# A change to a kernel

A Trainium2 kernel in raw Bass. Each change is traced through the code before it is run; then its result is given, and at the end why.

## The inputs

From the reference program:

~~~python
kernel_name = 'mk_adaln_attn_ffn_d2_seqx_r8_00ec2e'
~~~

The reference program's inputs, by name, type and shape:

~~~text
x: float32 [4, 256, 256]
fside_BxSxS_0: float32 [4, 256, 256]
cond_512: float32 [4, 64]
L0_cond_w: float32 [256]
L0_cond_u: float32 [256]
L0_attn_Wq: float32 [256, 256]
L0_attn_bq: float32 [256]
L0_attn_Wk: float32 [256, 256]
L0_attn_bk: float32 [256]
L0_attn_Wv: float32 [256, 256]
L0_attn_bv: float32 [256]
L0_attn_Wo: float32 [256, 256]
L0_attn_bo: float32 [256]
L0_cond2_w: float32 [256]
L0_cond2_u: float32 [256]
L0_ffn_W1: float32 [1024, 256]
L0_ffn_b1: float32 [1024]
L0_ffn_W2: float32 [256, 1024]
L0_ffn_b2: float32 [256]
L1_cond_w: float32 [256]
L1_cond_u: float32 [256]
L1_attn_Wq: float32 [256, 256]
L1_attn_Wk: float32 [256, 256]
L1_attn_Wv: float32 [256, 256]
L1_attn_Wb: float32 [256, 16]
L1_attn_bb: float32 [16]
L1_attn_Wo: float32 [256, 256]
L1_cond2_w: float32 [256]
L1_cond2_u: float32 [256]
L1_ffn_wg: float32 [256, 8]
L1_ffn_fc1_w: float32 [8, 256, 1024]
L1_ffn_fc1_b: float32 [8, 1024]
L1_ffn_fc2_w: float32 [8, 1024, 256]
L1_ffn_fc2_b: float32 [8, 256]
~~~

## The kernel

This version passes the check below. Parts that the changes do not touch are left out, as marked.

~~~python
from contextlib import ExitStack
import numpy as np
import concourse.bass as bass
from concourse import mybir
F32 = mybir.dt.float32
F32R = mybir.dt.float32r
BF16 = mybir.dt.bfloat16
I32 = mybir.dt.int32
ALU = mybir.AluOpType
ACT = mybir.ActivationFunctionType
AX = mybir.AxisListType
P = 128
B, T, D = 4, 256, 256
N = B * T
CT = D // P
H = 16
HD = D // H
HALF = HD // 2
QT = T // P
VW = HD + 1
NW = 2
NV = 3
GH = 4
NG = H // GH
GHS = (4, 2)
NGS = tuple(H // g for g in GHS)
HID = 1024
MT = HID // P
E = 8
CAP = 2 * N // E
TD = 64
NT = N // P
BLK = 32
NB = P // BLK
NS = T // BLK
HQ = 4
Q4 = H // HQ
QP = Q4 // 2
KG = 5
KP = 4
NK = 3
VB = Q4 * HD + Q4
RUNS_Q = ((0, 1), (0, 2), (1, 3), (0, 1))
RUNS_K = ((0, 2), (0, 2), (0, 1), (2, 3))
SROWS = sum(hi - lo for lo, hi in RUNS_Q) * HD
MROWS = SROWS + 2
MASKED = -1e30
NO_KEY = 1e20
TWO_BF16_ONES = float(np.array([0x3F803F80], np.uint32).view(np.float32)[0])
EXP30 = float(np.exp(np.float32(30.0)))
ROUND = 12582912.0
QMAX = 7.0
THRESHOLD = 0.05
SCORE_SCALE = 1.0 / HD ** 0.5
PRODUCTS = ((0, 0), (0, 1), (1, 0))
RINGS = {
# ... lines 57 to 71 left out
BANKS = {"big": ((0, 1, 2), (3, 4, 5)), "mid": ((0, 1), (2, 3)), "small": ((6,), (7,))}
def ring_of(step):
    if (step[0], None) in RINGS:
        return RINGS[step[0], None]
    return RINGS.get((step[0], step[1] if len(step) > 1 else None))
def group_blocks(g):
    return {0: (7,), 1: (0, 6), 2: (1, 5), 3: (2, 4), 4: (3,)}[g]
def later_blocks(g):
    return {0: (0,), 1: (1, 6), 2: (2, 5), 3: (3, 4)}[g]
def spread(chain, ahead):
    o = []
    for i, unit in enumerate(chain):
        o += [unit] + ahead[i * len(ahead) // len(chain):(i + 1) * len(ahead) // len(chain)]
    return o
def make_order():
    def groups(kind, layer, b):
        n = {"kscores": KG, "kprobs": KP}.get(kind, NGS[layer])
        return [(kind, layer, b, j) for j in range(n)]
# ... lines 90 to 114 left out
    def keys_then_queries(b):
        return [("proj", 1, b, 1), ("split", 1, b, 1), ("proj", 1, b, 0), ("split", 1, b, 0)]
    o += [("requant", 0), ("gate", 2, 0)] + keys_then_queries(0) + [("qload", 0), ("vproj", 0), ("requant", 1), ("gate", 2, 1)]
    o += keys_then_queries(1) + [("qload", 1), ("vproj", 1), ("requant", 2), ("requant", 3), ("gate", 2, 2)]
    o += groups("kscores", 1, 0) + [("kmax", 1, 0)] + groups("scores", 1, 0)[:4] + [("kdiag", 0), ("den", 0), ("blocks", 0)]
    o += groups("kprobs", 1, 0) + groups("scores", 1, 0)[4:] + [("minus", 1, 0), ("max", 1, 0)]
    o += groups("kscores", 1, 1) + [("kmax", 1, 1)] + keys_then_queries(2)
    o += groups("probs", 1, 0) + [("qload", 2), ("kdiag", 1)] + groups("kprobs", 1, 1) + [("vproj", 2)]
    def one_each(steps):
        return [[step] for step in steps]
    def queries(b):
        return one_each(groups("scores", 1, b)) + [[("minus", 1, b), ("max", 1, b)]]
    def out(b):
        return [[("oT", 1, b)], [("wo", 1, b), ("gate", 3, b)]]
    p1, p2, p3 = (one_each(groups("probs", 1, b)) for b in range(1, B))
    ahead = [queries(1) + one_each(groups("kscores", 1, 2)) + [[("kmax", 1, 2)], [("gate", 2, 3)], [("proj", 1, 3, 1), ("split", 1, 3, 1)],
                                                             [("proj", 1, 3, 0), ("split", 1, 3, 0)], [("vproj", 3)], [("kdiag", 2)]],
             [[("otr", 1, 0)]] + p1[:3] + [[("oT", 1, 0)]] + p1[3:6] + out(0)[1:] + p1[6:] + [[("qload", 3)]]
             + one_each(groups("kscores", 1, 3)) + [[("kmax", 1, 3)]] + queries(2)[:4] + [[("kdiag", 3)]] + queries(2)[4:],
             [[("otr", 1, 1)]] + p2[:3] + [[("oT", 1, 1)]] + p2[3:6] + out(1)[1:] + p2[6:] + queries(3),
             [[("otr", 1, 2)]] + p3[:3] + [[("oT", 1, 2)]] + p3[3:6] + out(2)[1:] + p3[6:]]
    for b in range(B):
        solve = [[("inverse", b)] + ([("den", b + 1), ("blocks", b + 1)] if b + 1 < B else []) + [("solve", b, 0, 0), ("solve", b, 0, 1)]]
        for s in range(1, NS):
            solve += [[(kind, b, s - (kind == "update"), half) for half in range(2)] for kind in ("update", "solve")]
        o += sum(spread(solve, ahead[b]), [])
        if b + 2 < B:
            o += groups("kprobs", 1, b + 2)[:3]
        o += [("pv", 1, b)]
        if b + 2 < B:
            o += groups("kprobs", 1, b + 2)[3:]
    o += [("otr", 1, B - 1)] + sum(out(B - 1), [])
    o += [("route",)] + [("ytok", i) for i in range(B)] + [("choice", 0), ("rank", 0), ("choice", 1), ("rank", 1)]
    o += [("xtok", i) for i in range(B)]
    o += [("wsplit", 0, 0), ("wsplit", 0, 1), ("wsplit", 1, 0), ("wsplit", 1, 1), ("dispT", 0), ("up", 0, 0), ("dispT", 1), ("hsplit", 0, 0), ("up", 0, 1)]
    for e in range(E - 2):
        o += [("hsplit", e, 1), ("wsplit", e + 2, 0), ("up", e + 1, 0), ("dispT", e + 2), ("hsplit", e + 1, 0), ("down", e),
              ("wsplit", e + 2, 1), ("up", e + 1, 1)]
    o += [("hsplit", E - 2, 1), ("up", E - 1, 0), ("hsplit", E - 1, 0), ("down", E - 2), ("up", E - 1, 1), ("hsplit", E - 1, 1),
          ("down", E - 1)]
    o += [("early", t) for t in range(NT)] + [("late", t) for t in range(NT)]
    return o
ORDER = make_order()
def lag(order):
    o, held, solving = [], [], False
    for step in order:
        chain = step[0] in ("inverse", "update", "solve", "den", "blocks")
        if step[0] == "inverse":
            solving = True
        if solving and not chain:
            if step[0:2] == ("gate", 2):
                o.append(step)
                continue
            if step[0] == "minus" or step[0] == "kscores" and step[3] == KG - 1:
                o += held + [step]
                held = []
                continue
            if ring_of(step) and any(ring_of(h) for h in held):
                o += held
                held = []
            held.append(step)
            continue
        o.append(step)
        if step[0] == "solve" and step[2] == NS - 1 or not solving:
            solving = solving and step[-1] == 0
        if step[0] in ("update", "solve") and step[-1] == 1 or not solving:
            o += held
            held = []
    return o + held
DVE_ORDER = lag(ORDER)
# ... lines 185 to 189 left out
    for step in ORDER:
# ... lines 191 to 196 left out
        before = {}
# ... lines 198 to 200 left out
        after = {}
# ... lines 202 to 208 left out
USE = count_rings()
NUMBER = {}
for _step in ORDER:
    NUMBER[_step] = sum(1 for s in NUMBER if s[0] == _step[0])
CONSTS = {"ident": P, "tri": P, "ones": P, "cos": T, "sin": CT * T, "masks": 4 * P, "rev": E,
          "trash": 2 * NT}
CONST_W = sum(CONSTS.values())
CONST_AT = {}
# ... lines 217 to 220 left out
COLS = {"w": 4 * CT, "u": 4 * CT, "bq": CT, "bk": CT, "bo": CT, "b1": MT, "b2": CT, "fb1": E * MT}
COL_W = sum(COLS.values())
COL_AT = {}
# ... lines 224 to 227 left out
PARTS_W = 2 * 2 * (CT * HID + MT * D + MT * CAP + CT * CAP)
def program(nc, d):
    with ExitStack() as ctx:
        def sem(name):
            return ctx.enter_context(nc.semaphore(name))
        words = (nc.sbuf_usable_end - nc.sbuf_base) // 4 - 16
        with nc.sbuf_tensor("arena", [P, words], F32) as arena:
            pass
        ctx.enter_context(nc.sbuf_tensor("below_parts", [P, words - PARTS_W], F32))
        psum = ctx.enter_context(nc.psum_tensor("psum", [P, 8, 512], F32))
        top = [0]
        def take(n, at=None):
            if at is None:
                at, top[0] = top[0], top[0] + n
                assert top[0] <= words, (top[0], words)
            return arena[:, at:at + n]
        def v3(ap, a):
            return ap.rearrange("p (a b) -> p a b", a=a)
# ... lines 246 to 252 left out
        QK, KQ, QK_STRICT, KQ_STRICT = range(4)
# ... lines 254 to 260 left out
        G = [v3(take(CT * N), CT) for _ in range(2)]
        wq, wk, wo = (v3(take(CT * D), CT) for _ in range(3))
        wvb_flat = take(CT * HQ * VB)
        wv = v3(wvb_flat[:, 0:CT * D], CT)
        wvb = wvb_flat.rearrange("p (c q n) -> p c q n", c=CT, q=HQ)
        wgate = v3(wvb_flat[:, 0:CT * E], CT)
        th = v3(take(CT * T), CT)
# ... lines 268 to 280 left out
        uaug = uflat[:, 0:QT * H * VW].rearrange("p (t h e) -> p t h e", t=QT, h=H)
        vz = [f[:, 0:NS * Q4 * HD].rearrange("p (s q e) -> p s q e", s=NS, q=Q4) for f in vflat]
        prob = take(H * (T + P)).rearrange("p (h t) -> p h t", h=H)
        otok = v3(take(QT * D), QT)
# ... lines 285 to 293 left out
        w1 = v3(take(CT * HID), CT)
        w2 = v3(take(MT * D), MT)
        e_end = top[0]
        top[0] = r2
        later = [[take(Q4 * (T - (s + 1) * BLK)).rearrange("p (q i) -> p q i", q=Q4) for s in range(NS - 1)]
                 for _ in range(2)]
        ublk = take(NS * Q4 * BLK).rearrange("p (s q e) -> p s q e", s=NS, q=Q4)
        diag = take(BLK * BLK)
        blkA = take(BLK * BLK)
        blkX = take(BLK * BLK)
        blkT = take(BLK * BLK // 4)
        invT = [take(BLK * BLK) for _ in range(2)]
        cT = take(BLK)
        beta = [take(NS * Q4) for _ in range(2)]
        ncc = [take(NS * Q4) for _ in range(B)]
        nbias = take(NS * Q4)
        stack["k", 2] = take(H * T // 2).bitcast(BF16).rearrange("p (h t) -> p h t", h=H)
        vz.append(take(NS * Q4 * HD).rearrange("p (s q e) -> p s q e", s=NS, q=Q4))
        zz = c_["masks"][:, 0:Q4 * HD].rearrange("p (q e) -> p q e", q=Q4)
        accn = c_["masks"][:, P:P + Q4 * BLK].rearrange("p (q e) -> p q e", q=Q4)
        top[0] = max(top[0], e_end)
        def oraw(layer, b):
            return v3(oraw0 if layer == 0 else invT[b % 2], 4)
        top_all = top[0]
        top[0] = r1
        fcw = [(v3(take(CT * HID), CT), v3(take(MT * D), MT)) for _ in range(NW)]
        b2b = v3(G[0].rearrange("p a b -> p (a b)"), E)
        ytok_flat = take(NT * D)
        ytok = v3(ytok_flat, NT)
        xtok = v3(take(NT * D), NT)
        dtok = [v3(ytok_flat[:, i * 2 * D:(i + 1) * 2 * D], 2) for i in range(2)]
        eo = [v3(ytok_flat[:, i * 2 * D:(i + 1) * 2 * D], 2) for i in range(2, 4)]
        got = [v3(fcw[0][i].rearrange("p a b -> p (a b)"), NT) for i in range(2)]
        outt = v3(fcw[1][0].rearrange("p a b -> p (a b)"), NT)
        rt = take(24 * NT * E)
        idx = take(4 * NT).bitcast(I32)
        assert top[0] <= words - PARTS_W, (top[0], words, PARTS_W, r1)
        top[0] = max(top[0], top_all)
        def parts_of(name, rows, n):
            return [[ctx.enter_context(nc.sbuf_tensor(f"{name}_{which}_parts{i}", [P, rows, n], F32R))
                     for which in ("first", "second")] for i in range(2)]
        w_parts = [parts_of("fc1", CT, HID), parts_of("fc2", MT, D)]
        h_parts = parts_of("hidden", MT, CAP)
# ... lines 337 to 341 left out
        def tern_tmp(i):
            return v3(tern_flat, (CT, MT)[i])
        def x_count(g, b):
            return (g - 1) * B + b + 1
        def stack_of(name, layer, b):
            return b % (NK if layer and name == "k" else 2)
        def stack_count(name, layer, b):
            loads = [(l, i) for l in range(layer + 1) for i in range(B) if (l, i) <= (layer, b) and (l or name != "kq")
                     and stack_of(name, l, i) == stack_of(name, layer, b)]
            return 16 * len(RUNS_Q) * len(loads)
        def row_count(name, layer, b):
            n = b // 2 + 1
            if layer and name == "q":
                n += B // 2
            return 16 * n * (1 if name == "q" else HQ)
        R = {}
        rt_at = [0]
        def ra(n):
            rt_at[0] += n
            return rt[:, rt_at[0] - n:rt_at[0]]
        for k in ("logit", "exp", "score", "score2", "t1"):
            R[k] = ra(NT * E)
        for k in ("oh", "pre"):
            R[k] = [ra(NT * E) for _ in range(2)]
        for k in ("mx", "sum", "rec"):
            R[k] = ra(NT)
        for k in ("m", "key", "gate", "pos", "valid", "slot", "tmp", "base"):
            R[k] = [ra(NT) for _ in range(2)]
        idx_s = [idx[:, s * NT:(s + 1) * NT] for s in range(2)]
        idx_g = [idx[:, (2 + s) * NT:(3 + s) * NT] for s in range(2)]
        def big(slot, bank):
            return psum[:, 3 * slot + bank, :]
        def wide(slot):
            return psum[:, 3 * slot:3 * slot + 2, :]
        def pair(slot):
            return psum[:, 2 * slot:2 * slot + 2, :]
        def two(layer, slot):
            return pair(slot) if layer else wide(slot)
        def one(layer, slot):
            return two(layer, slot)[:, 0, :]
        def heads_of(layer, slot):
            if layer:
                return (pair(slot)[:, 0, :].rearrange("p (h t) -> p h t", h=GHS[1]),
                        pair(slot)[:, 1, 0:GHS[1] * P].rearrange("p (h t) -> p h t", h=GHS[1]))
            return (wide(slot).rearrange("p a (h t) -> p (a h) t", h=2),
                    big(slot, 2).rearrange("p (h t) -> p h t", h=GH))
        def block_cols(slot, most, n):
            at = 0 if n == most else 2 * most
            return pair(slot)[:, :, at:at + 2 * n].rearrange("p a (q n) -> p a q n", q=QP)
        def score_cols(slot, g, s):
            return block_cols(slot, T - g * BLK, (s + 1) * BLK)
        def later_cols(slot, g, s):
            return block_cols(slot, T - (g + 1) * BLK, T - (s + 1) * BLK)
        def acc(half):
            return psum[:, 4 + half, :].rearrange("p (q i) -> p q i", q=QP)
        def single(slot):
            return psum[:, 6 + slot, :]
        loaded = {k: sem(f"loaded_{k}") for k in
                  ("columns", "const", "cond", "fs", "fs_rest", "x", "att0", "tern", "beta", "wv1", "att1")}
        written = {r: sem(f"{r}_psum_written") for r in BANKS}
        freed = {(r, s, e): sem(f"{r}_slot{s}_freed_by_{e}")
# ... lines 403 to 413 left out
        nbias_ready = sem("minus_max_ready")
        gate_ready = sem("gate_ready")
        tanh_ready = sem("tanh_ready")
        gated = sem("gated")
        x_ready = sem("x_ready")
        parts_ready = [sem(f"{n}_parts_ready") for n in ("q", "k")]
        stacked = {(o, p): sem(f"stacked_{o}{p}") for o in ("q", "k", "kq") for p in range(NK if o == "k" else 2)}
        parts_stored = [sem(f"{n}_parts_stored") for n in ("q", "k")]
        mparts_ready = {k: sem(f"{k}_parts_ready") for k in ("max", "kmax")}
        mrows = {(o, p): sem(f"max_rows_{o}{p}") for o in ("q", "kq") for p in range(2)}
        tern_in = sem("ternary_abs")
        tern_max = sem("ternary_max")
        tern_sum = sem("ternary_sums")
        tern_abs = sem("ternary_absolute")
        tern_cnt = sem("ternary_counts")
        w_first = sem("expert_weight_first_parts")
        w_second = [sem(f"expert_fc{i + 1}_second_parts") for i in range(2)]
        h_whole = sem("expert_hidden_activated")
        tern_ready = sem("ternary_ready")
        amax_in, amax_out = sem("quant_max_in"), sem("quant_max_out")
        blocks_ready = sem("blocks_ready")
        inv_ready = sem("inverses_ready")
        invT_ready = sem("inverses_T_ready")
        z_ready = sem("rhs_ready")
        acc_written = sem("updates_written")
        pad_ready = sem("zero_columns_ready")
        u_moved = sem("solution_moved")
        zeroed = sem("zero_rows_ready")
        disp_zero = sem("dispatch_zeroed")
        logits_exp_in, logits_exp = sem("logits_in"), sem("logits_exp")
        choice_ready = sem("choice_ready")
        rt_ready = sem("indices_ready")
        scattered = sem("scattered")
        gather_ready = sem("gather_indices_ready")
        w_loaded = [sem(f"expert_weights_{i}") for i in range(NW)]
        b2_loaded = sem("expert_bias_loaded")
        dtok_loaded = [sem(f"dispatched_{i}") for i in range(2)]
        eo_stored = [sem(f"expert_out_stored_{i}") for i in range(2)]
        gathered = [[sem(f"gathered_{k}_{t}") for t in range(NT)] for k in ("early", "late")]
        out_ready = sem("out_ready")
        stored = sem("out_stored")
        block = ctx.enter_context(nc.Block())
        HALVES = [slice(i * H // 2, (i + 1) * H // 2) for i in range(2)]
        def bt(b):
            return slice(b * T, (b + 1) * T)
        def wait_done(eng, step, by):
            ring, slot, n, before, after = USE[step]
            eng.wait_ge(freed[ring, slot, by], after[by])
        def wait_pe(eng, step):
            eng.wait_ge(written[USE[step][0]], USE[step][2] + 1)
        Z_PER_B = 2 * (NS - 1)
        def z_count(b, s, half):
            return Z_PER_B * b + 2 * (s - 1) + half + 1
        def upd_count(b, s, half):
            return Z_PER_B * b + 2 * s + half + 1
        @block.sync
        def _(sp):
            sp.dma_start(cond, d["cond"].rearrange("(o b) t -> o b t", o=1).to_broadcast([P, B, TD])).then_inc(loaded["cond"], 16)
            sp.dma_start(cols, d["columns"]).then_inc(loaded["columns"], 16)
            sp.dma_start(fsT[:, :, bt(0)], d["fsT"][:, :, bt(0)]).then_inc(loaded["fs"], 16)
            sp.dma_start(fsT[:, :, T:N], d["fsT"][:, :, T:N]).then_inc(loaded["fs_rest"], 16)
            sp.dma_start(const, d["consts"]).then_inc(loaded["const"], 16)
            sp.dma_start(xT, d["xT"]).then_inc(loaded["x"], 16)
            for w_, n_ in ((wq, "wq0"), (wk, "wk0"), (wv, "wv0"), (wo, "wo0")):
                sp.dma_start(w_, d[n_]).then_inc(loaded["att0"], 16)
            sp.dma_start(bvb, d["bv"].rearrange("(o c) -> o c", o=1).to_broadcast([P, D])).then_inc(loaded["att0"], 16)
            for hh in range(HQ):
                sp.dma_start(bbb[hh * BLK:(hh + 1) * BLK, :], d["bb"].rearrange("(h q) -> h q", h=HQ)[hh:hh + 1, :].to_broadcast(
                    [BLK, Q4])).then_inc(loaded["beta"], 16)
            sp.dma_start(w1, d["w1T"]).then_inc(loaded["tern"], 16)
            sp.dma_start(w2, d["w2T"]).then_inc(loaded["tern"], 16)
            sp.wait_ge(zeroed, 1)
            sp.dma_start(d["disp"][0:E * CAP, :].rearrange("(p a) c -> p a c", p=P),
                         zero.unsqueeze(1).to_broadcast([P, E * CAP // P, D])).then_inc(disp_zero, 16)
            def load_expert(e):
                for i in range(2):
                    if e >= NW:
                        sp.wait_ge(w_second[i], e - NW + 1)
                    sp.dma_start(fcw[e % NW][i], d[("fc1", "fc2")[i]][e]).then_inc(w_loaded[e % NW], 16)
            def load_dispatched(e):
                if e >= 2:
                    wait_pe(sp, ("dispT", e - 2))
                sp.dma_start(dtok[e % 2], d["disp"][e * CAP:(e + 1) * CAP, :].rearrange("(s p) c -> p s c", p=P)
                             ).then_inc(dtok_loaded[e % 2], 16)
            def load_stack(name, layer, b, i, runs):
                at = stack_of(name, layer, b)
                rows = d["parts"][layer * B + b, i].rearrange("a c (e h) t -> (a c e) h t", h=H)
                r = 0
                for lo, hi in runs:
                    sp.dma_start(stack[name, at][r:r + (hi - lo) * HD, :, :], rows[lo * HD:hi * HD, :, :]
                                 ).then_inc(stacked[name, at], 16)
                    r += (hi - lo) * HD
            for step in ORDER:
# ... lines 507 to 537 left out
                elif kind in ("max", "kmax"):
# ... lines 539 to 545 left out
                    else:
                        for hh in range(HQ):
                            sp.dma_start(stack[name, b % 2][SROWS:MROWS, hh * Q4:(hh + 1) * Q4, :],
                                         src[0:2 * NS * Q4, hh * BLK:(hh + 1) * BLK]).then_inc(mrows[name, b % 2], 16)
                elif kind == "wo" and step[1] == 0 and step[2] == B - 1:
                    wait_pe(sp, step)
                    sp.dma_start(wvb[:, :, :, 0:Q4 * HD], d["wv1"].rearrange("p c (h n) -> p c h n", h=HQ)).then_inc(loaded["wv1"], 16)
                    sp.dma_start(wvb[:, :, :, Q4 * HD:VB], d["wb"].rearrange("p c (h n) -> p c h n", h=HQ)).then_inc(loaded["wv1"], 16)
                elif kind == "solve" and step[3] == 1:
                    _, b, s, _ = step
                    t, r = divmod(s, NB)
                    for half in range(2):
                        wait_done(sp, ("solve", b, s, half), "dve")
                    if b and s == 0:
                        wait_pe(sp, ("pv", 1, b - 1))
                    for hh in range(HQ):
                        sp.dma_start(uaug[r * BLK:(r + 1) * BLK, t, hh * Q4:(hh + 1) * Q4, 0:HD], ublk[hh * BLK:(hh + 1) * BLK, s, :, 0:HD]
                                     ).then_inc(u_moved, 16)
                elif kind == "route":
                    sp.wait_ge(gated, NUMBER["gate", 3, B - 1] + 1)
                    for e in range(NW):
                        load_expert(e)
                    sp.dma_start(b2b, d["fb2"].rearrange("(o e) c -> o e c", o=1).to_broadcast([P, E, D])).then_inc(b2_loaded, 16)
                elif kind == "up" and step[1] == 0:
                    load_expert(NW + step[2])
# ... lines 571 to 590 left out
        def _(pe):
            def acquire(step):
                ring, slot, n, before, after = USE[step]
                for key in before:
                    pe.wait_ge(freed[key], before[key])
                return slot
            def mm(out, lhsT, rhs, start=True, stop=True):
                return nc.tensor.matmul(out, lhsT, rhs, start=start, stop=stop)
            def wrote(step, ins):
                ins.then_inc(written[USE[step][0]], 1)
            count = {}
            for step in ORDER:
# ... lines 603 to 738 left out
                elif kind == "pv":
# ... lines 740 to 744 left out
                    else:
                        pe.wait_ge(u_moved, 16 * HQ * NS * (b + 1))
                        val = uflat
                    slot = acquire(step)
# ... lines 749 to 803 left out
                elif kind == "update":
                    _, b, s, half = step
                    wait_done(pe, ("solve", b, s, half), "dve")
                    if s == 0:
                        wait_done(pe, ("kprobs", 1, b, KP - 1), "act")
                        if b == 0:
                            pe.wait_ge(pad_ready, 1)
                    for qq in range(QP):
                        q = half * QP + qq
# ... lines 813 to 818 left out
                elif kind == "solve":
                    _, b, s, half = step
                    if s == 0:
                        pe.wait_ge(invT_ready, b + 1)
                        wait_done(pe, ("vproj", b), "act")
                    else:
# ... lines 825 to 901 left out
        def _(act):
            own = [0]
            def step_(ins):
                own[0] += 1
                ins.then_inc(act_own, 1)
            def settle():
                act.wait_ge(act_own, own[0])
            def filled(step):
                wait_pe(act, step)
                return USE[step][1]
            def give_back(step, ins):
                ins.then_inc(freed[USE[step][0], USE[step][1], "act"], 1)
            A = nc.scalar.activation
            act.wait_ge(exps_ready, 1)
            A(tf[:, B:2 * B], tf[:, 0:B], ACT.Exp, scale=-1.0).then_inc(ek_ready, 1)
            act.wait_ge(loaded["columns"], 16)
            A(small[:, 0:4 * CT], col["w"], ACT.Exp).then_inc(ek_ready, 1)
            for step in ORDER:
# ... lines 920 to 1005 left out
                elif kind == "kdiag":
                    b = step[1]
                    slot = filled(step)
                    if b:
                        act.wait_ge(blocks_ready, b)
                    else:
                        act.wait_ge(gate_ready, NUMBER["weigh", 3, B - 1] + 1)
                    give_back(step, A(diag, pair(slot).rearrange("p a n -> p (a n)"), ACT.Exp))
                elif kind == "kprobs":
                    _, layer, b, g = step
                    slot = filled(step)
                    if g == 0 and b >= 2:
                        act.wait_ge(acc_written, upd_count(b - 2, NS - 2, 1))
                    for s in later_blocks(g):
                        ins = A(later[b % 2][s].rearrange("p (a q) i -> p a q i", a=2), later_cols(slot, g, s), ACT.Exp)
# ... lines 1021 to 1035 left out
                elif kind == "pv":
# ... lines 1037 to 1044 left out
                    else:
                        wait_pe(act, ("solve", b, NS - 1, 1))
                        act.wait_ge(invT_ready, b + 1)
                    give_back(step, A(oraw(layer, b), two(layer, slot).rearrange("p a (g t) -> p (a g) t", g=2), ACT.Copy))
                elif kind == "oT":
# ... lines 1050 to 1100 left out
        def _(dve):
            V = nc.vector
            own = [0]
            def st(ins):
                own[0] += 1
                ins.then_inc(dve_own, 1)
            def settle():
                dve.wait_ge(dve_own, own[0])
            def link(ins):
                st(ins)
                settle()
            def filled(step):
                wait_pe(dve, step)
                return USE[step][1]
            def give_back(step, ins):
                ins.then_inc(freed[USE[step][0], USE[step][1], "dve"], 1)
            def after_give_back(step):
                wait_done(dve, step, "dve")
            def r3(name, s=None):
                return v3(R[name] if s is None else R[name][s], NT)
            def e8(ap):
                return ap.unsqueeze(2).to_broadcast([P, NT, E])
# ... lines 1123 to 1138 left out
            for step in DVE_ORDER:
# ... lines 1140 to 1230 left out
                elif kind == "kscores":
# ... lines 1232 to 1249 left out
                    if g == KG - 1:
                        dve.wait_ge(nbias_ready, NUMBER[step] + 1)
                        V.nop().then_inc(mparts_ready["kmax"], 1)
                elif kind == "scores":
                    _, layer, b, j = step
# ... lines 1255 to 1285 left out
                elif kind == "wo":
# ... lines 1287 to 1301 left out
                    after_give_back(step)
                    V.nop().then_inc(x_ready, 1)
                elif kind == "largest":
                    i = step[1]
# ... lines 1306 to 1309 left out
                elif kind == "ternary":
# ... lines 1311 to 1319 left out
                    link(V.tensor_scalar(tmp, w_, s_[:, 36:37], None, ALU.is_gt))
                    link(V.scalar_tensor_tensor(out=tmp, in0=w_, scalar=s_[:, 37:38], in1=tmp, op0=ALU.is_lt,
                                                op1=ALU.subtract))
                    link(V.scalar_tensor_tensor(out=w_, in0=w_, scalar=1.0, in1=tmp, op0=ALU.mult, op1=ALU.mult,
                                                accum_out=s_[:, 42 + 2 * i:43 + 2 * i]))
                    V.tensor_copy(w_, tmp).then_inc(tern_cnt, 1)
                elif kind == "alpha":
                    i = step[1]
# ... lines 1328 to 1334 left out
                elif kind == "fc2":
                    _, h, c = step
                    n = NUMBER[step]
                    wait_done(dve, step, "act")
                    st(V.tensor_reduce(small[:, 60 + n:61 + n], ffn[:, c, h * 512:(h + 1) * 512], axis=AX.X,
                                       op=ALU.max, apply_absolute_value=True))
                elif kind == "quant":
                    settle()
                    V.tensor_reduce(small[:, 64:65], small[:, 60:64], axis=AX.X, op=ALU.max).then_inc(amax_in, 1)
                    dve.wait_ge(amax_out, 1)
# ... lines 1345 to 1354 left out
                elif kind == "vproj":
                    b = step[1]
                    slot = filled(step)
                    if b == 0:
                        dve.wait_ge(loaded["beta"], 16 * HQ)
                    wait_done(dve, step, "act")
                    src = pair(slot)[:, :, 0:NB * VB].rearrange("p a (s n) -> p a s n", s=NB)[:, :, :, Q4 * HD:VB]
                    dst = beta[b % 2].rearrange("p (a s q) -> p a s q", a=2, q=Q4)
                    for a in range(2):
                        ins = V.tensor_tensor(dst[:, a], src[:, a], bbb.unsqueeze(1).to_broadcast([P, NB, Q4]), ALU.add)
                        if a:
                            give_back(step, ins)
                        else:
                            st(ins)
                    settle()
                    after_give_back(step)
                elif kind == "den":
                    b = step[1]
                    wait_done(dve, ("kscores", 1, b, KG - 1), "act")
                    link(V.tensor_scalar_max(ncc[b], ncc[b], 1e-20))
                    link(V.reciprocal(ncc[b], ncc[b]))
                    link(V.scalar_tensor_tensor(out=ncc[b], in0=ncc[b], scalar=-1.0, in1=beta[b % 2], op0=ALU.mult,
                                                op1=ALU.mult))
                elif kind == "blocks":
                    b = step[1]
                    if b:
                        dve.wait_ge(inv_ready, b)
                    wait_done(dve, ("kdiag", b), "act")
                    st(V.transpose(cT, ncc[b]))
                    st(V.transpose(blkA.rearrange("p (i j) -> p i j", i=BLK), diag.rearrange("p (n i) -> p i n", i=BLK)))
                    settle()
                    V.nop().then_inc(blocks_ready, 1)
                elif kind == "inverse":
                    b = step[1]
                    dve.wait_ge(inv_ready, b + 1)
                    if b >= 2:
                        wait_pe(dve, ("otr", 1, b - 2))
                    V.transpose(invT[b % 2].rearrange("p (n i) -> p i n", i=BLK),
                                blkX.rearrange("p (i j) -> p i j", i=BLK)).then_inc(invT_ready, 1)
                    dve.wait_ge(invT_ready, b + 1)
                elif kind == "update":
                    _, b, s, half = step
                    qs = slice(half * QP, (half + 1) * QP)
                    dve.wait_ge(acc_written, upd_count(b, s, half))
                    link(V.transpose(accn[:, qs], acc(half)[:, :, (s + 1) * BLK:(s + 2) * BLK]))
                    for q in range(half * QP, (half + 1) * QP):
                        n = (s + 1) * Q4 + q
                        ins = V.scalar_tensor_tensor(out=zz[:, q], in0=accn[:, q, 0:HD], scalar=ncc[b][:, n:n + 1],
                                                     in1=vz[b][:, s + 1, q], op0=ALU.mult, op1=ALU.add)
                        if q % QP:
                            ins.then_inc(z_ready, 1)
                        else:
                            st(ins)
                elif kind == "solve":
                    _, b, s, half = step
                    slot = filled(step)
                    if b and s == 0:
                        dve.wait_ge(u_moved, 16 * HQ * NS * b)
                    give_back(step, V.tensor_copy(ublk[:, s, half * QP:(half + 1) * QP, 0:HD],
                                                  single(slot)[:, 0:QP * HD].rearrange("p (q e) -> p q e", q=QP)))
                elif kind == "route":
                    slot = filled(step)
                    lg = v3(single(slot)[:, 0:NT * E], NT)
                    link(V.reduce_max(R["mx"], lg, AX.X))
                    give_back(step, V.tensor_tensor(r3("logit"), lg, e8(R["mx"]), ALU.subtract))
                    after_give_back(step)
                    V.nop().then_inc(logits_exp_in, 1)
                    dve.wait_ge(logits_exp, 1)
                    link(V.reduce_sum(R["sum"], r3("exp"), AX.X))
                    link(V.reciprocal(R["rec"], R["sum"]))
                    link(V.tensor_tensor(r3("score"), r3("exp"), e8(R["rec"]), ALU.mult))
                elif kind == "choice":
                    s = step[1]
                    revb = c_["rev"].unsqueeze(1).to_broadcast([P, NT, E])
                    cur = r3("score" if s == 0 else "score2")
                    oh, pre = r3("oh", s), r3("pre", s)
                    if s == 0:
                        link(V.memset(pre[:, 0], 0.0))
                    else:
# ... lines 1434 to 1440 left out
                    for t in range(1, NT):
                        link(V.tensor_tensor(pre[:, t], pre[:, t - 1], oh[:, t - 1], ALU.add))
                    V.nop().then_inc(choice_ready, 1)
                    if s == 0:
                        st(V.tensor_tensor(r3("pre", 1)[:, 0], pre[:, NT - 1], oh[:, NT - 1], ALU.add))
                elif kind == "rank":
                    s = step[1]
                    slot = filled(step)
                    pos, key, tmp = R["pos"][s], R["key"][s], R["tmp"][s]
                    tr = c_["trash"][:, s * NT:(s + 1) * NT]
                    give_back(step, V.tensor_tensor(R["t1"], single(slot)[:, 0:NT * E], R["oh"][s], ALU.mult))
                    after_give_back(step)
                    st(V.tensor_scalar(R["base"][s], key, -float(CAP), float(E * CAP - 1), ALU.mult, ALU.add))
                    link(V.reduce_sum(pos, r3("t1"), AX.X))
                    st(V.tensor_scalar(R["valid"][s], pos, float(CAP), None, ALU.is_le))
                    link(V.tensor_tensor(R["slot"][s], R["base"][s], pos, ALU.add))
                    link(V.tensor_tensor(tmp, R["slot"][s], tr, ALU.subtract))
                    link(V.tensor_tensor(tmp, tmp, R["valid"][s], ALU.mult))
                    link(V.tensor_tensor(tmp, tmp, tr, ALU.add))
                    V.tensor_copy(idx_s[s], tmp).then_inc(rt_ready, 1)
                    if s == 1:
                        dve.wait_ge(rt_ready, 2)
                        link(V.tensor_tensor(R["tmp"][0], R["m"][0], R["m"][1], ALU.add))
                        link(V.tensor_scalar_max(R["tmp"][0], R["tmp"][0], 1e-9))
                        link(V.reciprocal(R["tmp"][1], R["tmp"][0]))
                        for i in range(2):
                            link(V.tensor_tensor(R["gate"][i], R["m"][i], R["tmp"][1], ALU.mult))
                            st(V.tensor_tensor(R["gate"][i], R["gate"][i], R["valid"][i], ALU.mult))
                            link(V.tensor_tensor(R["slot"][i], R["slot"][i], R["valid"][i], ALU.mult))
                        first, last, swap, gap = R["key"][0], R["key"][1], R["pos"][0], R["pos"][1]
                        st(V.tensor_tensor(first, R["slot"][0], R["slot"][1], ALU.min))
                        st(V.tensor_tensor(last, R["slot"][0], R["slot"][1], ALU.max))
                        st(V.tensor_tensor(swap, R["slot"][0], R["slot"][1], ALU.is_gt))
# ... lines 1474 to 1528 left out
        def _(pool):
            own = [0]
            def link(ins):
                own[0] += 1
                ins.then_inc(pool_own, 1)
                pool.wait_ge(pool_own, own[0])
            RED = bass.bass_isa.ReduceOp
            G_ = nc.gpsimd
            def ones_rows(layer):
                for par in range(NK if layer else 2):
                    two = stack["k", par][SROWS:MROWS, :, :].rearrange("p h t -> p (h t)").bitcast(F32)
                    G_.memset(two, TWO_BF16_ONES).then_inc(ones_ready, 1)
                    pool.wait_ge(ones_ready, 2 * layer + par + 1)
            G_.memset(zero, 0.0).then_inc(zeroed, 1)
            pool.wait_ge(zeroed, 1)
            ones_rows(0)
            for flat in vflat + [uflat]:
                G_.memset(flat, 1.0).then_inc(aug_ready, 1)
            for step in ORDER:
                kind = step[0]
                if kind == "largest":
                    i = step[1]
                    pool.wait_ge(tern_in, i + 1)
                    G_.partition_all_reduce(small[:, 34 + i:35 + i], small[:, 32 + i:33 + i], P, RED.max
                                            ).then_inc(tern_max, 1)
                    pool.wait_ge(tern_max, i + 1)
                elif kind == "ternary":
                    i = step[1]
                    pool.wait_ge(tern_cnt, i + 1)
                    pool.wait_ge(tern_abs, i + 1)
                    G_.partition_all_reduce(small[:, 46 + 4 * i:48 + 4 * i], small[:, 42 + 2 * i:44 + 2 * i], P, RED.add
                                            ).then_inc(tern_sum, 1)
                    pool.wait_ge(tern_sum, i + 1)
                elif kind == "quant":
                    pool.wait_ge(amax_in, 1)
                    G_.partition_all_reduce(small[:, 65:66], small[:, 64:65], P, RED.max).then_inc(amax_out, 1)
                    pool.wait_ge(amax_out, 1)
                elif kind == "qload" and step[1] == 0:
                    wait_done(pool, ("fc2", 1, CT - 1), "act")
                    pool.wait_ge(parts_ready[0], B + 1)
                    ones_rows(1)
                    pool.wait_ge(gate_ready, NUMBER["weigh", 3, B - 1] + 1)
                    G_.memset(ublk, 0.0).then_inc(pad_ready, 1)
                elif kind == "wo" and step[1] == 0 and step[2] == B - 1:
                    wait_pe(pool, step)
                    for w_, n_ in ((wq, "wq1"), (wk, "wk1"), (wo, "wo1")):
                        G_.dma_start(w_, d[n_]).then_inc(loaded["att1"], 16)
                elif kind == "route":
                    wait_pe(pool, ("vproj", B - 1))
                    G_.dma_start(wgate, d["wg"]).then_inc(loaded["att1"], 16)
                elif kind == "blocks":
                    b = step[1]
                    pool.wait_ge(blocks_ready, b + 1)
                    if b:
                        pool.wait_ge(invT_ready, b)
                    A3 = blkA.rearrange("p (i j) -> p i j", i=BLK)
                    X3 = blkX.rearrange("p (i j) -> p i j", i=BLK)
                    link(G_.tensor_tensor(A3, A3, cT.unsqueeze(2).to_broadcast([P, BLK, BLK]), ALU.mult))
                    link(G_.memset(blkX, 0.0))
                    link(G_.affine_select(out=X3, in_=X3, compare_op=ALU.not_equal, fill=1.0, base=0,
                                          pattern=[[1, BLK], [-1, BLK]], channel_multiplier=0))
                    for k in range(BLK - 1):
                        rows, w = BLK - 1 - k, k + 1
                        tmp = blkT[:, 0:rows * w].rearrange("p (i j) -> p i j", i=rows)
                        link(G_.tensor_tensor(tmp, A3[:, k + 1:BLK, k:k + 1].to_broadcast([P, rows, w]),
                                              X3[:, k:k + 1, 0:w].to_broadcast([P, rows, w]), ALU.mult))
                        ins = G_.tensor_tensor(X3[:, k + 1:BLK, 0:w], X3[:, k + 1:BLK, 0:w], tmp, ALU.add)
                        if k < BLK - 2:
                            link(ins)
                        else:
                            ins.then_inc(inv_ready, 1)
                            pool.wait_ge(inv_ready, b + 1)
                elif kind == "wsplit" and step[2] == 1 and step[1] >= 2:
                    _, e, i = step
                    pool.wait_ge(w_second[1], e)
                    pool.wait_ge(w_first, NUMBER[step] + 1)
                    first, second = w_parts[1][e % 2]
                    G_.tensor_tensor(second[:], fcw[e % NW][1], first[:].bitcast(F32), ALU.subtract).then_inc(w_second[1], 1)
                elif kind == "dispT" and step[1] == 0:
                    wait_done(pool, ("ytok", B - 1), "act")
                    pool.wait_ge(disp_zero, 16)
                    for s in range(2):
                        pool.wait_ge(rt_ready, s + 1)
                        for t in range(NT):
                            G_.indirect_dma_start(out=d["disp"], out_offset=bass.IndirectOffsetOnAxis(
                                ap=idx_s[s][:, t:t + 1], axis=0), in_=ytok[:, t, :], in_offset=None
                            ).then_inc(scattered, 16)
                elif kind in ("early", "late"):
                    t = step[1]
                    i = ("early", "late").index(kind)
                    if t == 0:
                        pool.wait_ge(gather_ready, 2)
                        pool.wait_ge(eo_stored[0], 16 * (E // 2))
                        pool.wait_ge(eo_stored[1], 16 * (E // 2 - 1 + i))
                        pool.wait_ge(w_second[0], E)
                        pool.wait_ge(w_second[1], E)
                    G_.indirect_dma_start(out=got[i][:, t, :], out_offset=None,
                                          in_=d["eo"] if i else d["eo"][0:(E - 1) * CAP, :],
                                          in_offset=bass.IndirectOffsetOnAxis(ap=idx_g[i][:, t:t + 1], axis=0)
                                          ).then_inc(gathered[i][t], 16)
def _tables():
# ... lines 1630 to 1641 left out
    out["rev"] = np.tile(E - np.arange(E), (P, 1))
    out["trash"] = E * CAP + np.arange(2 * NT)[None, :] * P + p[:, None]
    return np.concatenate([np.asarray(out[k], np.float32) for k in CONSTS], axis=1)
def _rows(a):
    return np.ascontiguousarray(a.reshape(-1, P, a.shape[-1]).transpose(1, 0, 2))
def _col(a):
    return a.reshape(-1, P).T
def kernel(**inputs):
# ... lines 1650 to 1657 left out
    arrays = {
        "consts": _tables(), "columns": np.ascontiguousarray(np.concatenate(cols, axis=1)), "cond": a["cond_512"],
        "fsT": _rows(a["fside_BxSxS_0"].reshape(N, D).T), "xT": _rows(a["x"].reshape(N, D).T),
        "bv": a["L0_attn_bv"], "bb": a["L1_attn_bb"], "wb": _rows(a["L1_attn_Wb"]), "wg": _rows(a["L1_ffn_wg"]),
# ... lines 1662 to 1670 left out
    for name, arr in arrays.items():
        arrays[name] = np.ascontiguousarray(arr)
        d[name] = nc.dram_tensor(name, arr.shape, mybir.dt.from_np(arr.dtype), kind="ExternalInput").ap()
    d["parts"] = nc.dram_tensor("parts", (2 * B, 2, 3, CT, P, T), BF16, kind="Internal").ap()
    d["disp"] = nc.dram_tensor("dispatched", (E * CAP + 2 * N, D), F32, kind="Internal").ap()
    d["eo"] = nc.dram_tensor("expert_rows", (E * CAP, D), F32, kind="Internal").ap()
    d["out"] = nc.dram_tensor("out", (N, D), F32, kind="ExternalOutput").ap()
# ... lines 1678 to 1681 left out
~~~

## The check

Each version is built for the chip and then run in the instruction-level simulator with its race detector on. The run must end, and the outputs must be finite and agree with the reference within bounds. A version can fail by a data race, a semaphore race, a deadlock, NaN or inf, wrong values, a read of memory that it has not written, or a refusal by the build. The simulator fills memory that was never written with NaN and refuses most reads of bytes that still belong to an earlier tile.

## Change 1, to the kernel above

~~~diff
--- before.py
+++ after.py
@@ -134,10 +134,13 @@
              [[("otr", 1, 1)]] + p2[:3] + [[("oT", 1, 1)]] + p2[3:6] + out(1)[1:] + p2[6:] + queries(3),
              [[("otr", 1, 2)]] + p3[:3] + [[("oT", 1, 2)]] + p3[3:6] + out(2)[1:] + p3[6:]]
     for b in range(B):
+        if b == 0:
+            o += [("column", 0, k) for k in range(BLK - 1)]
         solve = [[("inverse", b)] + ([("den", b + 1), ("blocks", b + 1)] if b + 1 < B else []) + [("solve", b, 0, 0), ("solve", b, 0, 1)]]
         for s in range(1, NS):
             solve += [[(kind, b, s - (kind == "update"), half) for half in range(2)] for kind in ("update", "solve")]
-        o += sum(spread(solve, ahead[b]), [])
+        columns = one_each(("column", b + 1, k) for k in range(BLK - 1)) if b + 1 < B else []
+        o += sum(spread(spread(solve, ahead[b]), columns), [])
         if b + 2 < B:
             o += groups("kprobs", 1, b + 2)[:3]
         o += [("pv", 1, b)]
@@ -312,6 +315,7 @@
         zz = c_["masks"][:, 0:Q4 * HD].rearrange("p (q e) -> p q e", q=Q4)
         accn = c_["masks"][:, P:P + Q4 * BLK].rearrange("p (q e) -> p q e", q=Q4)
         top[0] = max(top[0], e_end)
+        A3, X3 = (f.rearrange("p (i j) -> p i j", i=BLK) for f in (blkA, blkX))
         def oraw(layer, b):
             return v3(oraw0 if layer == 0 else invT[b % 2], 4)
         top_all = top[0]
@@ -432,7 +436,6 @@
         tern_ready = sem("ternary_ready")
         amax_in, amax_out = sem("quant_max_in"), sem("quant_max_out")
         blocks_ready = sem("blocks_ready")
-        inv_ready = sem("inverses_ready")
         invT_ready = sem("inverses_T_ready")
         z_ready = sem("rhs_ready")
         acc_written = sem("updates_written")
@@ -1377,16 +1380,23 @@
                                                 op1=ALU.mult))
                 elif kind == "blocks":
                     b = step[1]
-                    if b:
-                        dve.wait_ge(inv_ready, b)
                     wait_done(dve, ("kdiag", b), "act")
-                    st(V.transpose(cT, ncc[b]))
-                    st(V.transpose(blkA.rearrange("p (i j) -> p i j", i=BLK), diag.rearrange("p (n i) -> p i n", i=BLK)))
-                    settle()
-                    V.nop().then_inc(blocks_ready, 1)
+                    st(V.memset(blkX, 0.0))
+                    link(V.transpose(cT, ncc[b]))
+                    V.transpose(blkA.rearrange("p (i j) -> p i j", i=BLK), diag.rearrange("p (n i) -> p i n", i=BLK)
+                                ).then_inc(blocks_ready, 1)
+                    dve.wait_ge(blocks_ready, b + 1)
+                    st(V.memset(blkX[:, 0:BLK * BLK:BLK + 1], 1.0))
+                    link(V.tensor_tensor(A3, A3, cT.unsqueeze(2).to_broadcast([P, BLK, BLK]), ALU.mult))
+                elif kind == "column":
+                    k = step[2]
+                    rows, w = BLK - 1 - k, k + 1
+                    tmp = blkT[:, 0:rows * w].rearrange("p (i j) -> p i j", i=rows)
+                    link(V.tensor_tensor(tmp, A3[:, k + 1:BLK, k:k + 1].to_broadcast([P, rows, w]),
+                                         X3[:, k:k + 1, 0:w].to_broadcast([P, rows, w]), ALU.mult))
+                    link(V.tensor_tensor(X3[:, k + 1:BLK, 0:w], X3[:, k + 1:BLK, 0:w], tmp, ALU.add))
                 elif kind == "inverse":
                     b = step[1]
-                    dve.wait_ge(inv_ready, b + 1)
                     if b >= 2:
                         wait_pe(dve, ("otr", 1, b - 2))
                     V.transpose(invT[b % 2].rearrange("p (n i) -> p i n", i=BLK),
@@ -1576,28 +1586,6 @@
                 elif kind == "route":
                     wait_pe(pool, ("vproj", B - 1))
                     G_.dma_start(wgate, d["wg"]).then_inc(loaded["att1"], 16)
-                elif kind == "blocks":
-                    b = step[1]
-                    pool.wait_ge(blocks_ready, b + 1)
-                    if b:
-                        pool.wait_ge(invT_ready, b)
-                    A3 = blkA.rearrange("p (i j) -> p i j", i=BLK)
-                    X3 = blkX.rearrange("p (i j) -> p i j", i=BLK)
-                    link(G_.tensor_tensor(A3, A3, cT.unsqueeze(2).to_broadcast([P, BLK, BLK]), ALU.mult))
-                    link(G_.memset(blkX, 0.0))
-                    link(G_.affine_select(out=X3, in_=X3, compare_op=ALU.not_equal, fill=1.0, base=0,
-                                          pattern=[[1, BLK], [-1, BLK]], channel_multiplier=0))
-                    for k in range(BLK - 1):
-                        rows, w = BLK - 1 - k, k + 1
-                        tmp = blkT[:, 0:rows * w].rearrange("p (i j) -> p i j", i=rows)
-                        link(G_.tensor_tensor(tmp, A3[:, k + 1:BLK, k:k + 1].to_broadcast([P, rows, w]),
-                                              X3[:, k:k + 1, 0:w].to_broadcast([P, rows, w]), ALU.mult))
-                        ins = G_.tensor_tensor(X3[:, k + 1:BLK, 0:w], X3[:, k + 1:BLK, 0:w], tmp, ALU.add)
-                        if k < BLK - 2:
-                            link(ins)
-                        else:
-                            ins.then_inc(inv_ready, 1)
-                            pool.wait_ge(inv_ready, b + 1)
                 elif kind == "wsplit" and step[2] == 1 and step[1] >= 2:
                     _, e, i = step
                     pool.wait_ge(w_second[1], e)
~~~

### Trace

1. The hunks, in order.
 - `make_order`: 31 `("column", 0, k)` steps before the loop's first unit. The columns of `b + 1` are spread through segment `b`.
 - Layout: `A3`, `X3` become shared views of `blkA`, `blkX`. No space is added.
 - Semaphores: `inv_ready` is deleted.
 - Vector: `blocks` now clears `blkX`, transposes into `cT` and `blkA`, sets the diagonal and scales `A3`. `column` is new and uses `blkT`. `inverse` loses its wait on `inv_ready`.
 - Pool: its whole `blocks` branch goes, with waits on `blocks_ready` and `invT_ready` and the increment of `inv_ready`.

2. Order. `solve` starts with one unit holding inverse, den, blocks and both solves of s=0, then has 14 units of two, so 15 units. `ahead[0]` has 9 + 5 + 6 = 20 units. The chain has 35 units and 31 columns. Unit 0 is followed by `columns[0:0]`, unit 1 by `columns[0:1]`, and unit 34 ends at 35*31//35 = 31. Every column of `b + 1` therefore follows `blocks` of `b + 1` and precedes `inverse` of `b + 1`. The other steps keep their relative order.

3. `lag`. Does `DVE_ORDER` keep that order? `column` is not in `chain`, so while `solving` it goes to `held`, which is first in, first out and is emitted at each half 1 of update or solve. At `("solve", b, 7, 1)` `solving` becomes False and `held` is emptied. Later columns are appended directly, before the next inverse. The `column` 0 steps come before any inverse and are appended directly. A column has no ring by any printed line (the `RINGS` table is left out), so the ring flush is not triggered by it. Order holds.

4. Matrix arithmetic. For k=0: 31 rows, w=1, 31 elements of `blkT`. For k=15: 16 rows, w=16, 256 elements, exactly `BLK * BLK // 4`. For k=30: 1 row, w=31. The update touches rows k+1 and up, columns 0..k, so the diagonal ones survive. `blkX[:, 0:1024:33]` gives indices 0 to 1023 in 32 elements, the right diagonal. All operands are fp32 in SBUF, which VectorE may use.

5. Same-engine hazards on Vector. The Trainium skill says in its VectorE page that the automatic drain after each op does not make a same-engine read after write safe, so each needs a wait or an explicit drain. `st(V.memset(blkX...))` followed by `link(V.transpose(cT...))` settles both. The `blkA` transpose is waited through `blocks_ready` at `b + 1`. The diagonal memset is settled by the `link` on `A3`. Both column instructions are `link`ed. `inverse` reads `blkX` after the last link, and its own completion is waited by `dve.wait_ge(invT_ready, b + 1)` before the next `blocks` clears `blkX`. These close.

6. Cross-engine hazards of the scratch. ACT overwrites `diag` in `kdiag` after `act.wait_ge(blocks_ready, b)`. That increment now rides on the transpose that reads `diag`, so it fires after the read. For b=0 the Vector memset of `blkX` follows `wait_done(dve, ("kdiag", b), "act")`, and that ACT write waited on `gate_ready` at the last weigh, the same gate as before for this region. No fault is visible there.

7. Waits that left with `inv_ready`. What else did it order? Pool runs in the order of `ORDER`. At `("qload", 0)` Pool executes `G_.memset(ublk, 0.0).then_inc(pad_ready, 1)`, and `("blocks", 0)` came later on that queue. Formerly Vector's `inverse` 0 waited on `inv_ready` at 1, raised by Pool behind that memset. So Vector's later writes to `ublk` had a path from the Pool memset. That path is now gone.

8. Who writes `ublk` first after the memset? Vector at `("solve", 0, 0, 0)`: `V.tensor_copy(ublk[:, s, half * QP:(half + 1) * QP, 0:HD], ...)`, here s=0, `q` 0 and 1, elements 0 to 15 of 32. The Pool memset covers all `NS * Q4 * BLK` = 1024 words per partition, these included. Is there another wait between them?
 - Vector in `solve`: only `filled(step)`, a wait on PE, since `b and s == 0` is false for b=0.
 - PE in `solve`, s=0: `pe.wait_ge(invT_ready, b + 1)` and `wait_done(pe, ("vproj", b), "act")`. The first is raised by Vector, which no longer hears from Pool; the second by ACT.
 - PE in `update`: `pe.wait_ge(pad_ready, 1)`, but only at `("update", 0, 0, 0)`, which follows both solves of s=0 and itself waits for `("solve", b, s, half)` by Vector. It is too late for the copy.

9. Could another Pool signal carry it? `ones_rows(1)` increments `ones_ready` before the `ublk` memset, so it says nothing of that memset. After `("qload", 0)` the next printed Pool step is now `("route",)`, whose `att1` increment waits for PE's `("vproj", B - 1)`, which comes after the first `solve` steps in the order. `gate_ready` is something Pool waits on, not something it raises here. `kdiag` on ACT waits on the same value, which shows only that both start after the gate. No printed path from the memset to the copy remains. The left-out lines of PE's solve and the rest of Vector's loop could hold one, but the printed `pad_ready` wait sits in `update`.

10. Other effects. A late memset would zero part of `u`, but in simulated time the memset is early, with many scores, kprobs and 31 columns between, so values would likely be right. There is no new cycle: `column` waits only on Vector's own counter, and Pool only loses waits. Pool's `wgate` load still waits on `wait_pe(pool, ("vproj", B - 1))`. Any remaining use of `inv_ready` would have to be in unseen lines; none is printed.

11. Weighing. The arithmetic, the order and the scratch buffers hold. The one fault is the dropped side effect of `inv_ready`: the Pool memset of `ublk` and Vector's first solution copy write the same bytes with no ordering on any schedule. The race detector should report these two writes before any output is compared. A pass would need a hidden path from the Pool memset to Vector's first `solve`, such as a wait on `pad_ready`.

Verdict before the run: it fails with a data race (chance of passing: 10 in 100).

### Result

The version failed with a data race.

~~~text
RaceCondition: Single-core race (core 0)
WRITE(arena) without proper synchronization with prior op WRITE(arena) which is Pool instruction #24, but this WRITE is only synchronized with Pool instructions through #23.
Prior Instruction I-10333 :  PL Memset wait:S[gate_ready]>=16 out=[dt.float32@arena_set+42968:[[53205, 128], [1, 1024]]] mode=Const constant=0  update:S[zero_columns_ready]++1
Current Instruction I-8849 : DVE TensorCopy wait:S[small_psum_written]>=8 out=[dt.float32@arena_set+42968:[[53205, 128], [32, 2], [1, 16]]] in=[dt.float32@psum_set+3584:[[4096, 128], [1, 32]]]  update:S[small_slot1_freed_by_dve]++1
~~~

## Trying a fix

Steps 7 and 8 found this fault: Pool instruction #24 is the `ublk` memset that raises `zero_columns_ready` (`pad_ready`), and the DVE TensorCopy is a first `solve` copy, covered through #23 only. The repair supplies a Vector wait on `pad_ready` before that copy, where the two writers meet.

~~~diff
--- before.py
+++ after.py
@@ -1419,4 +1419,6 @@
                     _, b, s, half = step
                     slot = filled(step)
+                    if b == 0 and s == 0:
+                        dve.wait_ge(pad_ready, 1)
                     if b and s == 0:
                         dve.wait_ge(u_moved, 16 * HQ * NS * b)
~~~

`pad_ready` is raised once, by the memset itself, so a wait for 1 orders every Vector write to `ublk` after it. The memset waits only for layer 0 work, the last `weigh` and query parts that Vector finishes before its first `solve`, so no cycle appears. PE's own wait in `update` stays. The remaining risk is another order that `inv_ready` carried in left-out lines; columns, scratch and diagonal are settled by printed waits. Chance of passing: 88 in 100.

The patched version passed the check.

The run confirms that the wait on `pad_ready` removes the race and that no fault hidden behind it stops the check; the patched version was not run on a chip. It cures the fault and keeps the inverse on Vector. The wait for half 1 repeats that of half 0. A wait in PE's `solve` for b = 0 and s = 0 would serve too. That Vector finishes the query parts is a guess at left-out lines.

## Why change 1 failed

Engines are ordered only through semaphores, as the Trainium skill's architecture overview says. Before the change, Pool raised `inv_ready` behind the memset on its queue, and Vector's `inverse` waited for it, which ordered the copy as a side effect. On a chip a late memset could erase solved values. Nothing orders the pair in the failing version; whether the memset would land late on a chip was not run.

The trace in hindsight. The trace reached the real cause. Step 7 decided it by asking what else `inv_ready` had ordered, and step 8 found the copy. The counts of 15, 20, 35 and 31 also recount correctly. Step 8 is wrong in one detail: PE's wait on `pad_ready` does not run only at `("update", 0, 0, 0)`. Its conditions are `s == 0` and `b == 0`, so it runs at `("update", 0, 0, 1)` too. Both come after the first copy, so the conclusion stands.

Step 9 and step 11 allowed that left-out lines might hold a path, and the result settles that doubt: none did. Step 10's "in simulated time the memset is early" is an estimate that no run measured. No second fault was named, and the patched version's pass agrees with the arithmetic and order in steps 2 to 6.

To carry over. When work moves from one engine to another and a semaphore between them is deleted, list every earlier read or write on the old engine's queue that its increment also covered, such as a one-time memset. Check that each later conflicting access to those bytes by another engine is still ordered after it, by a wait of its own or by a chain of other waits.
